# A change to a kernel

A Trainium2 kernel in Tile for eight cores. Each change is traced through the code before it is run; then its result is given, and at the end why.

## The inputs

From the reference program:

~~~python
kernel_name = 'mk_adaln_d1_jaxref_r8_edb1f9'
~~~

The reference program's inputs, by name, type and shape, before any split over the cores:

~~~text
L0_attn_x: bfloat16 [1, 2048, 256]
L0_attn_A_log: bfloat16 [256, 16]
L0_attn_D_param: bfloat16 [256]
L0_attn_x_proj_w: bfloat16 [160, 256]
L0_attn_dt_proj_w: bfloat16 [256, 128]
L0_attn_dt_proj_b: bfloat16 [256]
L0_ffn_gate_w: bfloat16 [704, 256]
L0_ffn_up_w: bfloat16 [704, 256]
L0_ffn_down_w: bfloat16 [256, 704]
L0_ffn_gate_s: bfloat16 [704]
L0_ffn_up_s: bfloat16 [704]
L0_ffn_down_s: bfloat16 [256]
L0_c: bfloat16 [1, 256]
L0_wmod: bfloat16 [256, 1536]
~~~

## The kernel

This version passes the check below.

~~~python
import numpy as np
import concourse.bass as bass
import concourse.tile as tile
from concourse import mybir
from concourse.libnrt import ArmIdentity
from concourse.replica_groups import get_dma_mask_from_physical
DT = mybir.dt
ALU = mybir.AluOpType
AF = mybir.ActivationFunctionType
AX = mybir.AxisListType
F32, BF = DT.float32, DT.bfloat16
NR = 88
EIGHT = ("core_a", "core_b", "hbm")
ALL = [list(range(8))]
def input_shard_spec():
    return {"L0_attn_x": (None, EIGHT, None), "L0_ffn_gate_w": (EIGHT, None), "L0_ffn_up_w": (EIGHT, None),
            "L0_ffn_down_w": (EIGHT, None), "L0_ffn_gate_s": (EIGHT,), "L0_ffn_up_s": (EIGHT,), "L0_ffn_down_s": (EIGHT,)}
def kernel(tc, ins, outs):
    nc = tc.nc
    V, S, P, T, Y = nc.vector, nc.scalar, nc.gpsimd, nc.tensor, nc.sync
    out = outs[0]
    x = ins["L0_attn_x"][0]
    mask_tab = nc.inline_tensor(np.tril(np.ones((8, 8), np.float32), -1), name="mask_tab")
    pid = nc.sync.partition_id()
    with tc.sbuf_pool(name="sb", bufs=1) as sb, tc.psum_pool(name="ps", bufs=1) as ps, \
            tc.tile_pool(name="dr", bufs=1, space=bass.MemoryType.DRAM) as dr:
        def t(shape, dt, name):
            return sb.tile(shape, dt, name=name)
        everyS = t([128, 8, 2], F32, "everyS")
        everyH = [t([128, 8, 16], F32, "everyH%d" % h) for h in range(2)]
        full = [t([128, 8, 256], BF, "full%d" % j) for j in range(2)]
        everyW = t([128, 8, 576], BF, "everyW")
        shared = [everyW[:], everyS[:], everyH[0][:], everyH[1][:], full[0][:], full[1][:]]
        eng = mybir.EngineType
        with tc.manual_schedule(engines={eng.PE, eng.DVE, eng.Activation, eng.Pool, eng.SP}):
            xt = t([128, 2, 256], BF, "xt")
            wmod = t([128, 2, 1536], BF, "wmod")
            ccol = t([128, 2], BF, "ccol")
            dtw = t([128, 2, 128], BF, "dtw")
            xpw = t([128, 256], BF, "xpw")
            bcw = t([32, 256], BF, "bcw")
            alog = t([128, 2, 16], BF, "alog")
            dtb = t([1, 256], BF, "dtb")
            dpar = t([128, 2], BF, "dpar")
            mask = t([128, 8], F32, "mask")
            sc = t([NR, 2], BF, "sc")
            dns = t([32, 1], BF, "dns")
            wn = t([NR, 2, 256], BF, "wn")
            dwn = t([32, 8, 96], BF, "dwn")
            wmg = t([128, 2, 128], BF, "wmg")
            sendW = t([128, 576], BF, "sendW")
            ident = t([128, 128], BF, "ident")
            zeros = t([128, 512], BF, "zeros")
            ones = t([1, 256], BF, "ones")
            mhalf = t([128, 2], F32, "mhalf")
            onec = t([128, 1], F32, "onec")
            epsc = t([128, 1], F32, "epsc")
            cap = t([128, 1], F32, "cap")
            Sp = t([128, 2, 9], F32, "Sp")
            dumo = t([1, 8], F32, "dumo")
            apr = [t([128, 16, 128], F32, "apr%d" % h) for h in range(2)]
            hs = [t([128, 16, 128], BF, "hs%d" % h) for h in range(2)]
            E = [t([128, 16, 130], BF, "E%d" % h) for h in range(2)]
            wa = [t([128, 16, 128], BF, "wa%d" % h) for h in range(2)]
            qq = [t([128, 16, 128], BF, "qq%d" % h) for h in range(2)]
            ae = [t([128, 16, 128], BF, "ae%d" % h) for h in range(2)]
            G = [t([128, 16, 128], BF, "G%d" % h) for h in range(2)]
            ch = [[t([128, 16, 128], BF, "ch%d%d" % (h, j)) for j in range(2)] for h in range(2)]
            ec1 = t([128, 16, 128], BF, "ec1")
            ec0 = [t([128, 8, 128], BF, "ec0%d" % q) for q in range(2)]
            ch10 = [t([128, 8, 128], BF, "ch10%d" % q) for q in range(2)]
            sendH = [t([128, 16], F32, "sendH%d" % h) for h in range(2)]
            hc = [t([128, 16], F32, "hc%d" % h) for h in range(2)]
            hw = [t([128, 16, 8], F32, "hw%d" % h) for h in range(2)]
            dH = t([128, 16, 128], BF, "dH")
            Eh = t([128, 16, 128], BF, "Eh")
            u = t([128, 16, 130], BF, "u")
            W = t([128, 2, 16, 8], F32, "W")
            py = [ps.tile([128, 256], F32, name="py%d" % j, tag="py%d" % j, bufs=1) for j in range(2)]
            def pa():
                return ps.tile([128, 512], F32, name="pa", tag="pa", bufs=3)
            def pb():
                return ps.tile([128, 512], F32, name="pb", tag="pb", bufs=2)
            def pm():
                return ps.tile([128, 512], F32, name="pm", tag="pm", bufs=1)
            def fl(ap):
                return ap.rearrange("p a b -> p (a b)")
            def diag(out_ap, col, n):
                P.affine_select(out=out_ap, in_=col.unsqueeze(2).to_broadcast([128, n, 128]), compare_op=ALU.is_equal,
                                fill=0.0, base=0, pattern=[[0, n], [-1, 128]], channel_multiplier=1)
            V.memset(wmg[:], 0.0)
            V.memset(dwn[:, :, 88:96], 0.0)
            wmv = ins["L0_wmod"].rearrange("(k p) n -> p k n", p=128)
            Y.dma_start(out=xt[:], in_=x.rearrange("(p two) d -> p two d", two=2))
            S.dma_start(out=dtw[:], in_=ins["L0_attn_dt_proj_w"].rearrange("(k p) r -> p k r", p=128))
            P.dma_start(out=alog[:], in_=ins["L0_attn_A_log"].rearrange("(k p) n -> p k n", p=128))
            Y.dma_start(out=ccol[:], in_=ins["L0_c"].rearrange("o (k p) -> p (o k)", p=128))
            Y.dma_start(out=wmod[:, :, 0:512], in_=wmv[:, :, 0:512])
            Y.dma_start(out=xpw[:], in_=ins["L0_attn_x_proj_w"][0:128, :])
            Y.dma_start(out=bcw[:], in_=ins["L0_attn_x_proj_w"][128:160, :])
            Y.dma_start(out=dtb[:], in_=ins["L0_attn_dt_proj_b"][:].unsqueeze(0))
            Y.dma_start(out=wmod[:, :, 512:768], in_=wmv[:, :, 512:768])
            for j, nm in enumerate(("gate", "up")):
                Y.dma_start(out=sc[:, j:j + 1], in_=ins["L0_ffn_%s_s" % nm].rearrange("(p o) -> p o", o=1))
            Y.dma_start(out=wmod[:, :, 768:1280], in_=wmv[:, :, 768:1280])
            Y.dma_start(out=dpar[:], in_=ins["L0_attn_D_param"].rearrange("(k p) -> p k", p=128))
            Y.dma_start(out=dns[:], in_=ins["L0_ffn_down_s"].rearrange("(p o) -> p o", o=1))
            Y.dma_start(out=mask[:], in_=mask_tab[bass.ds(pid, 1), :].to_broadcast([128, 8]))
            V.memset(ident[:], 0.0)
            V.memset(zeros[:], 0.0)
            V.memset(mhalf[:], -0.5)
            V.memset(onec[:], 1.0)
            V.memset(epsc[:], 1e-5)
            V.memset(cap[:], 30.0)
            V.memset(Sp[:], 0.0)
            V.memset(ones[:], 1.0)
            S.preload_act_table_set("natural_log_exp_and_others")
            P.affine_select(out=ident[:], in_=ident[:], compare_op=ALU.not_equal, fill=1.0, base=0,
                            pattern=[[-1, 128]], channel_multiplier=1)
            pidp = nc.gpsimd.partition_id()
            P.dma_start(out=wmg[:, :, 0:32], in_=wmv[:, :, bass.ds(pidp * 32 + 1280, 32)])
            def warm(*sizes):
                p = pm()
                for n in sizes:
                    T.matmul(p[:, 0:n], zeros[:, 0:128], zeros[:, 0:n], start=True, stop=True)
            for j in range(2):
                T.matmul(py[j][:], zeros[:, 0:128], zeros[:, 0:256], start=True, stop=False, skip_group_check=True)
            warm(512, 512, 512, 448)
            st = t([128, 2, 6], F32, "st")
            mv = t([128, 2, 2], F32, "mv")
            ve = t([128, 2], F32, "ve")
            rs = t([128, 2], F32, "rs")
            xn = t([128, 2, 256], BF, "xn")
            sg = t([128, 2], F32, "sg")
            cs = t([128, 2], BF, "cs")
            mod = t([128, 6, 2], F32, "mod")
            Ap = t([128, 2, 16], BF, "Ap")
            dA = [t([128, 16, 128], BF, "dA%d" % h) for h in range(2)]
            def modul(ms, p):
                for i, m in enumerate(ms):
                    for h in range(2):
                        for k in range(2):
                            c0 = m * 256 + h * 128
                            T.matmul(p[:, i * 2 + h:i * 2 + h + 1], wmg[:, k, :] if m == 5 else wmod[:, k, c0:c0 + 128], cs[:, k:k + 1],
                                     start=(k == 0), stop=(k == 1))
                return p
            def modev(p, lo, hi, c):
                V.tensor_copy(out=mod[:, lo:hi, :].rearrange("p a b -> p (a b)"), in_=p[:, lo * 2:hi * 2])
                V.tensor_scalar(out=mod[:, c, :], in0=mod[:, c, :], scalar1=1.0, scalar2=None, op0=ALU.add)
            for j in range(2):
                V.bn_stats(out=st[:, j, :], in_=xt[:, j, :])
            for j in range(2):
                V.bn_aggr(out=mv[:, j, :], in_=st[:, j, :])
            S.activation(out=sg[:], in_=ccol[:], func=AF.Exp, scale=-1.0)
            S.activation(out=ve[:], in_=mv[:, :, 1], func=AF.Ln, bias=epsc[:])
            S.activation(out=rs[:], in_=ve[:], func=AF.Exp, scale=-0.5)
            V.tensor_scalar(out=sg[:], in0=sg[:], scalar1=1.0, scalar2=None, op0=ALU.add)
            V.reciprocal(out=sg[:], in_=sg[:])
            V.tensor_tensor(out=cs[:], in0=sg[:], in1=ccol[:], op=ALU.mult)
            for j in range(2):
                V.tensor_scalar(out=xn[:, j, :], in0=xt[:, j, :], scalar1=mv[:, j, 0:1], scalar2=rs[:, j:j + 1],
                                op0=ALU.subtract, op1=ALU.mult)
            dtwT = t([128, 256], BF, "dtwT")
            pw = ps.tile([128, 2, 128], BF, name="pw", tag="pb", bufs=2)
            for k in range(2):
                T.transpose(pw[:, k, :], dtw[:, k, :], ident[:])
            S.copy(out=dtwT[:], in_=fl(pw[:]))
            warm(512, 320)
            S.activation(out=Ap[:], in_=alog[:], func=AF.Exp)
            diag(dA[0][:], Ap[:, 0, :], 16)
            diag(dA[1][:, 0:4, :], Ap[:, 1, 0:4], 4)
            w2 = t([128, 2, 256], BF, "w2")
            pq = pb()
            for k in range(2):
                T.matmul(pq[:, k * 256:(k + 1) * 256], xpw[:, k * 128:(k + 1) * 128], dtwT[:], start=True, stop=True)
            S.copy(out=fl(w2[:]), in_=pq[:])
            warm(96)
            modev(modul((0, 1), pa()), 0, 2, 1)
            wbc = t([128, 2, 32], BF, "wbc")
            pw2 = ps.tile([128, 2, 32], BF, name="pw2", tag="pb", bufs=2)
            for k in range(2):
                T.transpose(pw2[:, k, :], bcw[:, k * 128:(k + 1) * 128], ident[0:32, 0:32])
            S.copy(out=wbc[:], in_=pw2[:])
            dx = t([128, 2, 256], BF, "dx")
            dxt = t([128, 2, 256], BF, "dxt")
            dsum = t([128, 2, 128], BF, "dsum")
            Sb = t([128, 2, 128], BF, "Sb")
            sendS = t([128, 2], F32, "sendS")
            cbm = t([128, 16], F32, "cbm")
            cb = t([128, 1], F32, "cb")
            dcb = t([128, 128], BF, "dcb")
            dD = t([128, 2, 128], BF, "dD")
            gt = t([128, 2, 2], F32, "gt")
            gm = t([128, 2, 2], F32, "gm")
            dsf = t([32, 1], F32, "dsf")
            ddn = t([32, 32], BF, "ddn")
            z = t([128, 2, 128], BF, "z")
            dga = t([128, 2, 128], BF, "dga")
            mga = t([128, 2, 8], F32, "mga")
            dpg = t([128, 2], F32, "dpg")
            dsc = t([NR, 2, 96], BF, "dsc")
            Sm = t([128, 2, 8], F32, "Sm")
            px = ps.tile([128, 2, 256], BF, name="px", tag="pa", bufs=3)
            for j in range(2):
                for h in range(2):
                    T.transpose(px[:, h, j * 128:(j + 1) * 128], xn[:, j, h * 128:(h + 1) * 128], ident[:])
            pgt = ps.tile([128, 2, 2], F32, name="pgt", tag="pa", bufs=3)
            warm(512, 384)
            modul((2, 5), fl(pgt[:]))
            pd = [pb(), pb()]
            for h in range(2):
                T.matmul(pd[h][:, 0:256], dtb[:, h * 128:(h + 1) * 128], ones[:], start=True, stop=False, skip_group_check=True)
            hT = t([128, 2, 256], BF, "hT")
            V.tensor_scalar(out=hT[:, 0, :], in0=px[:, 0, :], scalar1=mod[:, 1, 0:1], scalar2=mod[:, 0, 0:1],
                            op0=ALU.mult, op1=ALU.add)
            V.tensor_scalar(out=hT[:, 1, :], in0=px[:, 1, :], scalar1=mod[:, 1, 1:2], scalar2=mod[:, 0, 1:2],
                            op0=ALU.mult, op1=ALU.add)
            for k in range(2):
                for h in range(2):
                    T.matmul(pd[h][:, 0:256], w2[:, k, h * 128:(h + 1) * 128], hT[:, k, :], start=False, stop=(k == 1), skip_group_check=True)
            pbt = pm()
            for j in range(2):
                for k in range(2):
                    T.matmul(pbt[:, j * 32:(j + 1) * 32], hT[:, k, j * 128:(j + 1) * 128], wbc[:, k, :],
                             start=(k == 0), stop=(k == 1))
            bct = t([128, 2, 32], BF, "bct")
            pcc = pa()
            for k in range(2):
                T.matmul(pcc[0:16, 0:256], wbc[:, k, 16:32], hT[:, k, :], start=(k == 0), stop=(k == 1))
            spt = [t([128, 256], F32, "spt%d" % h) for h in range(2)]
            dl = t([128, 2, 256], BF, "dl")
            S.activation(out=spt[0][:], in_=pd[0][:, 0:256], func=AF.Relu, scale=-1.0, bias=cap[:])
            S.activation(out=spt[0][:], in_=spt[0][:], func=AF.Exp, scale=-1.0, bias=cap[:])
            S.activation(out=spt[0][:], in_=spt[0][:], func=AF.Ln, bias=onec[:])
            V.tensor_scalar(out=spt[1][:], in0=pd[1][:, 0:256], scalar1=30.0, scalar2=None, op0=ALU.min)
            S.activation(out=spt[1][:], in_=spt[1][:], func=AF.Exp)
            S.activation(out=spt[1][:], in_=spt[1][:], func=AF.Ln, bias=onec[:])
            V.tensor_copy(out=fl(bct[:]), in_=pbt[:, 0:64])
            V.tensor_scalar(out=gt[:], in0=pgt[:], scalar1=0.0, scalar2=2.0, op0=ALU.is_ge, op1=ALU.mult)
            V.tensor_copy(out=gm[:], in_=pgt[:])
            V.tensor_scalar(out=dsc[:, 0, :], in0=ident[0:NR, 0:96], scalar1=sc[:, 0:1], scalar2=None, op0=ALU.mult)
            V.scalar_tensor_tensor(out=gm[:], in0=gm[:], scalar=-1.0, in1=gm[:], op0=ALU.mult, op1=ALU.max)
            V.tensor_scalar(out=dsc[:, 1, :], in0=ident[0:NR, 0:96], scalar1=sc[:, 1:2], scalar2=None, op0=ALU.mult)
            V.tensor_scalar(out=gm[:], in0=gm[:], scalar1=0.25, scalar2=None, op0=ALU.max)
            V.scalar_tensor_tensor(out=gt[:], in0=gt[:], scalar=-1.0, in1=gm[:], op0=ALU.add, op1=ALU.mult)
            V.tensor_tensor(out=cbm[:], in0=bct[:, 0, 0:16], in1=bct[:, 0, 16:32], op=ALU.mult)
            def softplus(h):
                V.tensor_tensor(out=dl[:, h, :], in0=spt[h][:], in1=pd[h][:, 0:256], op=ALU.max)
            cc16 = t([16, 256], BF, "cc16")
            M = [t([128, 16, 128], BF, "M%d" % j) for j in range(2)]
            for q in range(2):
                for j in (1, 0):
                    diag(M[j][:, q * 4:q * 4 + 4, :], bct[:, j, q * 4:q * 4 + 4], 4)
            with tc.collective(replica_groups=ALL, shared_outs=shared, sems=6) as cc:
                def bcast(i, dst, srcap, acq):
                    cc.remote_dma_broadcast_einops(dst, srcap, remote_sem=cc.sems[i], repeat="R p f -> S p R f")
                    cc.wait_inc(cc.sems[i], 16, acquire=[acq])
                def A1(g):
                    h, ns = g // 4, slice((g % 4) * 4, (g % 4) * 4 + 4)
                    pe = pa()
                    T.matmul(pe[:], dl[:, h, 128:256], fl(dA[h][:, ns, :]), start=True, stop=True)
                    S.activation(out=fl(wa[h][:, ns, :]), in_=pe[:], func=AF.Exp, scale=-1.0)
                def A2(g):
                    h, ns = g // 4, slice((g % 4) * 4, (g % 4) * 4 + 4)
                    pe = pa()
                    for n in range(4):
                        T.matmul(pe[:, n * 128:(n + 1) * 128], dA[h][:, (g % 4) * 4 + n, :], dsum[:, h, :], start=True, stop=True)
                    S.activation(out=apr[h][:, ns, 1:128], in_=pe[:].rearrange("p (n k) -> p n k", n=4)[:, :, 1:128], func=AF.Exp, scale=-1.0)
                def Q(g):
                    h, ns = g // 4, slice((g % 4) * 4, (g % 4) * 4 + 4)
                    V.tensor_tensor(out=qq[h][:, ns, :], in0=wa[h][:, ns, :],
                                    in1=dxt[:, 0:1, h * 128:(h + 1) * 128].to_broadcast([128, 4, 128]), op=ALU.mult)
                pps = {}
                def PPa(g):
                    h, ns = g // 4, slice((g % 4) * 4, (g % 4) * 4 + 4)
                    pp = pps[g] = pb()
                    T.matmul(pp[:], dxt[:, 1, h * 128:(h + 1) * 128], fl(M[1][:, ns, :]), start=True, stop=False, skip_group_check=True)
                def PPb(g):
                    h, pp = g // 4, pps[g]
                    for n in range(4):
                        m = (g % 4) * 4 + n
                        T.matmul(pp[:, n * 128:(n + 1) * 128], qq[h][:, m, :], M[0][:, m, :], start=False, stop=(n == 3), skip_group_check=True)
                def PP(g):
                    PPa(g)
                    PPb(g)
                def SC(g):
                    h, ns = g // 4, slice((g % 4) * 4, (g % 4) * 4 + 4)
                    V.tensor_tensor_scan(out=fl(hs[h][:, ns, :]), data0=fl(apr[h][:, ns, :]), data1=pps[g][:],
                                         initial=0.0, op0=ALU.mult, op1=ALU.add)
                def P2x(g, rhs, o):
                    pe = pa()
                    for n in range(4):
                        T.matmul(pe[:, n * 128:(n + 1) * 128], dA[g // 4][:, (g % 4) * 4 + n, :], rhs, start=True, stop=True)
                    S.activation(out=o, in_=pe[:].rearrange("p (n k) -> p n k", n=4), func=AF.Exp, scale=-1.0)
                def P2a(g):
                    h, ns = g // 4, slice((g % 4) * 4, (g % 4) * 4 + 4)
                    P2x(g, dl[:, h, 0:128], ae[h][:, ns, :])
                def P2b(g):
                    h, ns = g // 4, slice((g % 4) * 4, (g % 4) * 4 + 4)
                    P2x(g, Sb[:, h, :], E[h][:, ns, 1:129])
                def mul(e, o, a, b, n0, n1):
                    e.tensor_tensor(out=o[:, n0:n1, :], in0=a[:, n0:n1, :], in1=b[:, n0:n1, :], op=ALU.mult)
                CR = t([128, 16, 256], BF, "CR")
                Co, Ce = CR[:, :, 128:256], CR[:, :, 0:128]
                def mG(e, h, n0, n1):
                    mul(e, G[h], ae[h], Ce, n0, n1)
                def mCH(h, j):
                    if h:
                        mul(V, ch[1][1], hs[1], Co, 0, 16)
                    elif j:
                        mul(V, ch[0][1], u[:, :, 1:129], Co, 0, 16)
                    else:
                        mul(V, ch[0][0], u[:, :, 0:128], G[0], 0, 16)
                def last_ch(q):
                    a = slice(q * 8, q * 8 + 8)
                    V.tensor_tensor(out=ch10[q][:, :, 1:128], in0=hs[1][:, a, 0:127], in1=G[1][:, a, 1:128], op=ALU.mult)
                def last_ec(q):
                    a = slice(q * 8, q * 8 + 8)
                    V.tensor_tensor(out=ec0[q][:], in0=E[1][:, a, 0:128], in1=G[1][:, a, :], op=ALU.mult)
                def weigh(h):
                    V.tensor_tensor(out=hw[h][:], in0=W[:, h], in1=everyH[h][:].rearrange("p j n -> p n j"), op=ALU.mult)
                def carry(h):
                    V.tensor_reduce(out=hc[h][:], in_=hw[h][:], op=ALU.add, axis=AX.X)
                def DX(h):
                    V.tensor_tensor(out=dx[:, h, :], in0=dl[:, h, :], in1=hT[:, h, :], op=ALU.mult)
                    V.tensor_tensor(out=dsum[:, h, :], in0=dl[:, h, 0:128], in1=dl[:, h, 128:256], op=ALU.add)
                def DXT(h):
                    pdx = ps.tile([128, 2, 128], BF, name="pdx%d" % h, tag="pm", bufs=1)
                    for j in range(2):
                        T.transpose(pdx[:, j, :], dx[:, h, j * 128:(j + 1) * 128], ident[:])
                    V.tensor_copy(out=dxt[:, :, h * 128:(h + 1) * 128], in_=pdx[:])
                def SB(h):
                    V.tensor_tensor_scan(out=Sb[:, h, :], data0=dsum[:, h, :], data1=zeros[:, 0:128], initial=0.0, op0=ALU.add, op1=ALU.add)
                cdr = dr.tile([16, 256], BF, name="cdr")
                softplus(0)
                A1(0)
                DX(0)
                softplus(1)
                DXT(0)
                A2(0)
                PPa(0)
                A1(1)
                A2(1)
                Q(0)
                PPb(0)
                V.tensor_copy(out=cc16[:], in_=pcc[0:16, 0:256])
                Y.dma_start(out=cdr[:], in_=cc16[:])
                Y.dma_start(out=CR[:], in_=cdr[:].unsqueeze(0).to_broadcast([128, 16, 256]))
                for j, nm in enumerate(("gate", "up")):
                    Y.dma_start(out=wn[:, j, :], in_=ins["L0_ffn_%s_w" % nm][:, :])
                Y.dma_start(out=dwn[:, :, 0:88], in_=ins["L0_ffn_down_w"].rearrange("p (r c) -> p r c", r=8))
                V.tensor_reduce(out=cb[:], in_=cbm[:], op=ALU.add, axis=AX.X)
                for h in range(2):
                    P.memset(apr[h][:, :, 0:1], 0.0)
                    P.memset(E[h][:, :, 0:1], 1.0)
                    P.memset(ch10[h][:, :, 0:1], 0.0)
                SC(0)
                DX(1)
                PPa(1)
                Q(1)
                PPb(1)
                DXT(1)
                A1(2)
                A2(2)
                SB(0)
                SB(1)
                V.tensor_copy(out=sendS[:], in_=Sb[:, :, 127])
                bcast(0, everyS[:], sendS[:], everyS[:])
                diag(M[1][:, 8:16, :], bct[:, 1, 8:16], 8)
                diag(M[0][:, 8:16, :], bct[:, 0, 8:16], 8)
                diag(dA[1][:, 4:8, :], Ap[:, 1, 4:8], 4)
                diag(dA[1][:, 8:16, :], Ap[:, 1, 8:16], 8)
                SC(1)
                Q(2)
                PP(2)
                A1(3)
                A2(3)
                diag(dga[:], gt[:, 0, :], 2)
                P.tensor_tensor(out=Sm[:], in0=everyS[:].rearrange("p j h -> p h j"), in1=mask[:].unsqueeze(1).to_broadcast([128, 2, 8]), op=ALU.mult)
                P.tensor_tensor(out=dpg[:], in0=gt[:, 0, :], in1=dpar[:], op=ALU.mult)
                P.tensor_tensor(out=dsf[:], in0=gt[0:32, 1, 0:1], in1=dns[:], op=ALU.mult)
                P.tensor_tensor(out=mga[:], in0=mask[:].unsqueeze(1).to_broadcast([128, 2, 8]), in1=gt[:, 0, :].unsqueeze(2).to_broadcast([128, 2, 8]), op=ALU.mult)
                diag(dD[:], dpg[:], 2)
                diag(dcb[:].unsqueeze(1), cb[:], 1)
                P2a(0)
                A1(4)
                A2(4)
                Q(3)
                PP(3)
                SC(2)
                P2a(1)
                mG(P, 0, 0, 4)
                for h in range(2):
                    V.tensor_tensor_scan(out=Sp[:, h, 7::-1], data0=Sm[:, h, ::-1], data1=zeros[:, 0:8], initial=0.0, op0=ALU.add, op1=ALU.add)
                A1(5)
                A2(5)
                V.tensor_scalar(out=ddn[:], in0=ident[0:32, 0:32], scalar1=dsf[:], scalar2=None, op0=ALU.mult)
                Q(4)
                PP(4)
                SC(3)
                P.tensor_copy(out=sendH[0][:], in_=hs[0][:, :, 127])
                for h in range(2):
                    P.tensor_tensor(out=W[:, h], in0=Ap[:, h, :].unsqueeze(2).to_broadcast([128, 16, 8]),
                                    in1=Sp[:, h, 1:9].unsqueeze(1).to_broadcast([128, 16, 8]), op=ALU.mult)
                bcast(1, everyH[0][:], sendH[0][:], everyH[0][:])
                mG(P, 0, 4, 8)
                P2a(2)
                A1(6)
                A2(6)
                S.activation(out=W[:], in_=W[:], func=AF.Exp, scale=-1.0)
                for h in range(2):
                    P.tensor_tensor(out=W[:, h], in0=W[:, h], in1=(mga[:, 1:2, :] if h else mask[:].unsqueeze(1)).to_broadcast([128, 16, 8]), op=ALU.mult)
                mG(P, 0, 8, 12)
                Q(5)
                PP(5)
                SC(4)
                P2a(3)
                mG(P, 0, 12, 16)
                A1(7)
                A2(7)
                Q(6)
                PP(6)
                SC(5)
                P2b(0)
                P2b(1)
                Q(7)
                PP(7)
                weigh(0)
                SC(6)
                carry(0)
                P2b(2)
                P2b(3)
                def eh(a, b):
                    P.tensor_tensor(out=Eh[:, a:b, :], in0=E[0][:, a:b, 1:129], in1=hc[0][:, a:b].unsqueeze(2).to_broadcast([128, b - a, 128]), op=ALU.mult)
                eh(4, 8)
                SC(7)
                P.tensor_copy(out=sendH[1][:], in_=hs[1][:, :, 127])
                bcast(2, everyH[1][:], sendH[1][:], everyH[1][:])
                eh(8, 12)
                eh(12, 16)
                P.tensor_copy(out=u[:, :, 0:1], in_=hc[0][:].unsqueeze(2))
                for g in range(4, 8):
                    P2b(g)
                pw3 = pb()
                for j in range(2):
                    for k in range(2):
                        c0 = (j * 2 + k) * 96
                        T.matmul(pw3[:, c0:c0 + 96], wn[:, j, k * 128:(k + 1) * 128], dsc[:, j, :], start=True, stop=True)
                svw = sendW[:].rearrange("p (c q) -> p c q", c=16)
                S.copy(out=svw[:, :, 0:24].rearrange("p c (jk a) -> p jk c a", a=6), in_=pw3[:, 0:384].rearrange("p (jk c a) -> p jk c a", jk=4, c=16))
                pw4 = pb()
                for a in range(6):
                    T.matmul(pw4[:, a * 32:a * 32 + 32], fl(dwn[:])[:, a::6], ddn[:], start=True, stop=True)
                S.copy(out=svw[:, :, 24:36].rearrange("p c (a e) -> p a c e", a=6), in_=pw4[:, 0:192].rearrange("p (a c e) -> p a c e", a=6, c=16))
                P2a(4)
                P2a(5)
                for j in range(2):
                    for h in range(2):
                        T.matmul(py[j][:, h * 128:(h + 1) * 128], hT[:, h, j * 128:(j + 1) * 128], dD[:, h, :], start=False, stop=False, skip_group_check=True)
                for j in range(2):
                    T.matmul(py[j][:], ident[:], xt[:, j, :], start=False, stop=False, skip_group_check=True)
                def ysum(h, j, a, rhs, last=False, n0=0, cnt=16):
                    for n in range(cnt):
                        T.matmul(py[j][:, h * 128:(h + 1) * 128], a[:, n, :], rhs[:, h, :] if rhs is dga else rhs[:, n0 + n, :], start=False,
                                 stop=(last and n == cnt - 1), skip_group_check=True)
                bcast(5, everyW[:], sendW[:], everyW[:])
                mCH(1, 1)
                ysum(1, 1, ch[1][1], dga)
                for n in range(4):
                    V.tensor_scalar(out=Eh[:, n, :], in0=E[0][:, n, 1:129], scalar1=hc[0][:, n:n + 1], scalar2=None, op0=ALU.mult)
                weigh(1)
                carry(1)
                V.tensor_tensor(out=u[:, :, 1:129], in0=hs[0][:], in1=Eh[:], op=ALU.add)
                diag(dH[:, 4:8, :], hc[1][:, 4:8], 4)
                diag(dH[:, 8:16, :], hc[1][:, 8:16], 8)
                for n in range(4):
                    S.activation(out=dH[:, n, :], in_=ident[:], func=AF.Copy, scale=hc[1][:, n:n + 1])
                P2a(6)
                P2a(7)
                pmo = ps.tile([128, 2, 2], F32, name="pmo", tag="pb", bufs=2)
                modul((3, 4), fl(pmo[:]))
                S.copy(out=mod[:, 3, :], in_=pmo[:, 0, :])
                S.activation(out=mod[:, 4, :], in_=pmo[:, 1, :], func=AF.Identity, bias=onec[:])
                pz = pm()
                for h in range(2):
                    T.matmul(pz[:, h * 128:(h + 1) * 128], dxt[:, 0, h * 128:(h + 1) * 128], dcb[:], start=True, stop=True)
                S.copy(out=fl(z[:]), in_=pz[:, 0:256])
                S.activation(out=dumo[:, 3:4], in_=z[0:1, 0, 0:1], func=AF.Silu)
                for h in range(2):
                    T.matmul(py[0][:, h * 128:(h + 1) * 128], z[:, h, :], dga[:, h, :], start=False, stop=False, skip_group_check=True)
                warm(512, 512)
                for a in (0, 4, 8):
                    mG(P, 1, a, a + 4)
                mCH(0, 1)
                ysum(0, 1, ch[0][1], dga)
                mul(V, ec1, E[1][:, :, 1:129], Co, 0, 16)
                ysum(1, 1, ec1, dH, True)
                mCH(0, 0)
                ysum(0, 0, ch[0][0], dga)
                x1 = t([128, 2, 256], F32, "x1")
                st2 = t([128, 2, 6], F32, "st2")
                mv2 = t([128, 2, 2], F32, "mv2")
                rs2 = t([128, 2], F32, "rs2")
                xn2 = [t([128, 256], BF, "xn2%d" % j) for j in range(2)]
                h2 = [[t([128, 128], BF, "h2%d%d" % (j, h)) for h in range(2)] for j in range(2)]
                sil = t([128, 2, 6, 128], BF, "sil")
                hd = t([128, 2, 6, 128], BF, "hd")
                res = t([128, 2, 256], BF, "res")
                ov = out[0].rearrange("(r p two) d -> p r two d", r=8, two=2)
                def x1stat(j):
                    V.bn_stats(out=st2[:, j, :], in_=py[j][:])
                    V.bn_aggr(out=mv2[:, j, :], in_=st2[:, j, :])
                    V.tensor_scalar(out=rs2[:, j:j + 1], in0=mv2[:, j, 1:2], scalar1=1e-5, scalar2=None, op0=ALU.add)
                    P.tensor_tensor(out=rs2[:, j:j + 1], in0=rs2[:, j:j + 1], in1=mhalf[:, 0:1], op=ALU.pow)
                def xnorm(j):
                    V.tensor_scalar(out=xn2[j][:], in0=py[j][:], scalar1=mv2[:, j, 0:1], scalar2=rs2[:, j:j + 1],
                                    op0=ALU.subtract, op1=ALU.mult)
                sq = t([128, 4], F32, "sq")
                scr = t([128, 256], BF, "scr")
                def act_norm():
                    nmu, ssq, nmr = sq[:, 1:2], sq[:, 2:3], sq[:, 3:4]
                    S.activation(out=x1[:, 1, :], in_=py[1][:], func=AF.Copy, accum_out=sq[:, 0:1])
                    P.tensor_scalar(out=nmu, in0=sq[:, 0:1], scalar1=-1.0 / 256, scalar2=None, op0=ALU.mult)
                    S.activation(out=scr[:], in_=x1[:, 1, :], func=AF.Square, bias=nmu, accum_out=ssq)
                    P.tensor_scalar(out=ssq, in0=ssq, scalar1=1.0 / 256, scalar2=1e-5, op0=ALU.mult, op1=ALU.add)
                    P.tensor_tensor(out=rs2[:, 1:2], in0=ssq, in1=mhalf[:, 0:1], op=ALU.pow)
                    P.tensor_tensor(out=nmr, in0=nmu, in1=rs2[:, 1:2], op=ALU.mult)
                    S.activation(out=xn2[1][:], in_=x1[:, 1, :], func=AF.Identity, scale=rs2[:, 1:2], bias=nmr)
                def hrows(j):
                    pt = [ps.tile([128, 128], BF, name="pt%d" % h, tag=tg, bufs=b) for h, (tg, b) in enumerate((("pb", 2), ("pm", 1)))]
                    for h in range(2):
                        T.transpose(pt[h][:], xn2[j][:, h * 128:(h + 1) * 128], ident[:])
                    return pt
                def hmod(j, pt):
                    S.activation(out=h2[j][0][:], in_=pt[0][:], func=AF.Identity, scale=mod[:, 4, 0:1], bias=mod[:, 3, 0:1])
                    if j:
                        S.activation(out=h2[j][1][:], in_=pt[1][:], func=AF.Identity, scale=mod[:, 4, 1:2], bias=mod[:, 3, 1:2])
                    else:
                        V.tensor_scalar(out=h2[j][1][:], in0=pt[1][:], scalar1=mod[:, 4, 1:2], scalar2=mod[:, 3, 1:2],
                                        op0=ALU.mult, op1=ALU.add)
                def x1copy(j):
                    S.copy(out=x1[:, j, :], in_=py[j][:])
                pgs = {}
                def GUmm(j, a, b, pg):
                    w = (b - a) * 128
                    pgs[j, a] = pg
                    for it in range(a, b):
                        for g_ in range(2):
                            c0 = g_ * w + (it - a) * 128
                            for k in range(2):
                                T.matmul(pg[:, c0:c0 + 128], fl(everyW[:])[:, (g_ * 2 + k) * 6 + it::36], h2[j][k][:], start=(k == 0), stop=(k == 1))
                def GUact(j, a, b):
                    S.activation(out=fl(sil[:, j, a:b, :]), in_=pgs[j, a][:, 0:(b - a) * 128], func=AF.Silu)
                def GU(j, a, b, pg=None):
                    GUmm(j, a, b, pg or pa())
                    GUact(j, a, b)
                def HD(j, a, b):
                    w = (b - a) * 128
                    V.tensor_tensor(out=fl(hd[:, j, a:b, :]), in0=fl(sil[:, j, a:b, :]), in1=pgs[j, a][:, w:2 * w], op=ALU.mult)
                pos = {}
                def DN(j, a, b):
                    if a == 0:
                        pos[j] = pb()
                    for it in range(a, b):
                        T.matmul(pos[j][:, 0:256].rearrange("p (rc e) -> p rc e", e=2), hd[:, j, it, :],
                                 everyW[:].rearrange("p r (c q) -> p (r c) q", q=36)[:, :, 24 + it * 2:26 + it * 2], start=(it == 0), stop=(it == 5))
                def RES(j):
                    V.tensor_tensor(out=res[:, j, :], in0=pos[j][:, 0:256], in1=x1[:, j, :], op=ALU.add)
                def FIN(j):
                    sem = cc.sems[4 - j]
                    for arm in tc.SwitchCoreId([eng.Pool, eng.SP], n=512):
                        chip = [ArmIdentity(arm // 8 * 8 + k, n=512) for k in range(8)]
                        to = next(c for c in chip if c.logical % 8 == 0).pa
                        masks = [get_dma_mask_from_physical(c.pa.phys, to.phys) for c in chip]
                        r = arm.logical % 8
                        cc.remote_dma(full[j][:, r, :], res[:, j, :], remote_sem=sem, pid=to.pnc, routing_id=to.rid,
                                      dma_engine_mask=masks[arm % 8])
                        if r == 0:
                            cc.wait_inc(sem, sum(bin(m).count("1") for m in masks), acquire=[full[j][:]])
                            Y.dma_start(out=ov[:, :, j, :], in_=full[j][:])
                V.tensor_tensor(out=G[1][:, 12:16, :], in0=ae[1][:, 12:16, :], in1=Ce[:, 12:16, :], op=ALU.mult)
                act_norm()
                last_ch(0)
                ysum(1, 0, ch10[0], dga, cnt=8)
                last_ch(1)
                ysum(1, 0, ch10[1], dga, cnt=8)
                last_ec(0)
                ysum(1, 0, ec0[0], dH, cnt=8)
                last_ec(1)
                ysum(1, 0, ec0[1], dH, True, n0=8, cnt=8)
                pt1 = hrows(1)
                hmod(1, pt1)
                x1stat(0)
                GU(1, 0, 2)
                GU(1, 2, 4)
                xnorm(0)
                HD(1, 0, 2)
                pt0 = ps.tile([128, 128], BF, name="pt0", tag="pb", bufs=2), ps.tile([128, 128], BF, name="pt1", tag="pm", bufs=1)
                g3 = pa()
                GUmm(1, 4, 6, g3)
                for h in range(2):
                    T.transpose(pt0[h][:], xn2[0][:, h * 128:(h + 1) * 128], ident[:])
                hmod(0, pt0)
                GUact(1, 4, 6)
                x1copy(0)
                HD(1, 2, 4)
                HD(1, 4, 6)
                GU(0, 0, 2)
                GU(0, 2, 4)
                DN(1, 0, 6)
                HD(0, 0, 2)
                GU(0, 4, 5)
                GU(0, 5, 6, py[1])
                HD(0, 2, 4)
                RES(1)
                FIN(1)
                DN(0, 0, 4)
                HD(0, 4, 5)
                DN(0, 4, 5)
                HD(0, 5, 6)
                DN(0, 5, 6)
                RES(0)
                FIN(0)
~~~

## The check

Each version is built for the chip and then run in the instruction-level simulator with its race detector on. The run must end, and the outputs must be finite and agree with the reference within bounds. A version can fail by a data race, a semaphore race, a deadlock, NaN or inf, wrong values, a read of memory that it has not written, or a refusal by the build. The simulator fills memory that was never written with NaN and refuses most reads of bytes that still belong to an earlier tile. Tile gives a tile its slot at its first write; tiles of one tag take their slots in the order in which the code first writes them, while other ready work may be reordered; a deadlock over slots is found when the kernel is built. The race detector takes semaphore waits and drains, with what follows from them, as order. Queue order serves between TensorE's matmuls and transposes, except in the row-tile case below; on another engine it does not order a compute instruction's write after an earlier compute instruction's read, whatever the distance. It also counts as data races, when nothing orders them, two engines on one PSUM bank and 32-partition quadrant, reads included; two matmuls from different row tiles of one tiling mode into one bank and quadrant; and two Pool instructions in which different Q7 cores both read or both write the same 16 partitions, the cores being counted from each operand's start partition. A wait on an engine's compute instruction covers its earlier compute instructions. Most reads of SBUF or PSUM bytes last written under another tensor's name are refused, padding included.

## Change 1, to the kernel above

~~~diff
--- before.py
+++ after.py
@@ -55,7 +55,6 @@
             mhalf = t([128, 2], F32, "mhalf")
             onec = t([128, 1], F32, "onec")
             epsc = t([128, 1], F32, "epsc")
-            cap = t([128, 1], F32, "cap")
             Sp = t([128, 2, 9], F32, "Sp")
             dumo = t([1, 8], F32, "dumo")
             apr = [t([128, 16, 128], F32, "apr%d" % h) for h in range(2)]
@@ -111,7 +110,6 @@
             V.memset(mhalf[:], -0.5)
             V.memset(onec[:], 1.0)
             V.memset(epsc[:], 1e-5)
-            V.memset(cap[:], 30.0)
             V.memset(Sp[:], 0.0)
             V.memset(ones[:], 1.0)
             S.preload_act_table_set("natural_log_exp_and_others")
@@ -170,12 +168,11 @@
             diag(dA[0][:], Ap[:, 0, :], 16)
             diag(dA[1][:, 0:4, :], Ap[:, 1, 0:4], 4)
             w2 = t([128, 2, 256], BF, "w2")
+            modev(modul((0, 1), pa()), 0, 2, 1)
             pq = pb()
             for k in range(2):
                 T.matmul(pq[:, k * 256:(k + 1) * 256], xpw[:, k * 128:(k + 1) * 128], dtwT[:], start=True, stop=True)
             S.copy(out=fl(w2[:]), in_=pq[:])
-            warm(96)
-            modev(modul((0, 1), pa()), 0, 2, 1)
             wbc = t([128, 2, 32], BF, "wbc")
             pw2 = ps.tile([128, 2, 32], BF, name="pw2", tag="pb", bufs=2)
             for k in range(2):
@@ -204,12 +201,12 @@
             for j in range(2):
                 for h in range(2):
                     T.transpose(px[:, h, j * 128:(j + 1) * 128], xn[:, j, h * 128:(h + 1) * 128], ident[:])
+            pd = [pb(), pb()]
+            for h in range(2):
+                T.matmul(pd[h][:, 0:256], dtb[:, h * 128:(h + 1) * 128], ones[:], start=True, stop=False, skip_group_check=True)
             pgt = ps.tile([128, 2, 2], F32, name="pgt", tag="pa", bufs=3)
             warm(512, 384)
             modul((2, 5), fl(pgt[:]))
-            pd = [pb(), pb()]
-            for h in range(2):
-                T.matmul(pd[h][:, 0:256], dtb[:, h * 128:(h + 1) * 128], ones[:], start=True, stop=False, skip_group_check=True)
             hT = t([128, 2, 256], BF, "hT")
             V.tensor_scalar(out=hT[:, 0, :], in0=px[:, 0, :], scalar1=mod[:, 1, 0:1], scalar2=mod[:, 0, 0:1],
                             op0=ALU.mult, op1=ALU.add)
@@ -227,26 +224,19 @@
             pcc = pa()
             for k in range(2):
                 T.matmul(pcc[0:16, 0:256], wbc[:, k, 16:32], hT[:, k, :], start=(k == 0), stop=(k == 1))
+            cc16 = t([16, 256], BF, "cc16")
             spt = [t([128, 256], F32, "spt%d" % h) for h in range(2)]
             dl = t([128, 2, 256], BF, "dl")
-            S.activation(out=spt[0][:], in_=pd[0][:, 0:256], func=AF.Relu, scale=-1.0, bias=cap[:])
-            S.activation(out=spt[0][:], in_=spt[0][:], func=AF.Exp, scale=-1.0, bias=cap[:])
-            S.activation(out=spt[0][:], in_=spt[0][:], func=AF.Ln, bias=onec[:])
-            V.tensor_scalar(out=spt[1][:], in0=pd[1][:, 0:256], scalar1=30.0, scalar2=None, op0=ALU.min)
-            S.activation(out=spt[1][:], in_=spt[1][:], func=AF.Exp)
-            S.activation(out=spt[1][:], in_=spt[1][:], func=AF.Ln, bias=onec[:])
+            for h in range(2):
+                V.tensor_scalar(out=spt[h][:], in0=pd[h][:, 0:256], scalar1=30.0, scalar2=None, op0=ALU.min)
+                S.activation(out=spt[h][:], in_=spt[h][:], func=AF.Exp)
+                S.activation(out=spt[h][:], in_=spt[h][:], func=AF.Ln, bias=1.0)
             V.tensor_copy(out=fl(bct[:]), in_=pbt[:, 0:64])
+            V.tensor_copy(out=cc16[:], in_=pcc[0:16, 0:256])
             V.tensor_scalar(out=gt[:], in0=pgt[:], scalar1=0.0, scalar2=2.0, op0=ALU.is_ge, op1=ALU.mult)
             V.tensor_copy(out=gm[:], in_=pgt[:])
-            V.tensor_scalar(out=dsc[:, 0, :], in0=ident[0:NR, 0:96], scalar1=sc[:, 0:1], scalar2=None, op0=ALU.mult)
-            V.scalar_tensor_tensor(out=gm[:], in0=gm[:], scalar=-1.0, in1=gm[:], op0=ALU.mult, op1=ALU.max)
-            V.tensor_scalar(out=dsc[:, 1, :], in0=ident[0:NR, 0:96], scalar1=sc[:, 1:2], scalar2=None, op0=ALU.mult)
-            V.tensor_scalar(out=gm[:], in0=gm[:], scalar1=0.25, scalar2=None, op0=ALU.max)
-            V.scalar_tensor_tensor(out=gt[:], in0=gt[:], scalar=-1.0, in1=gm[:], op0=ALU.add, op1=ALU.mult)
-            V.tensor_tensor(out=cbm[:], in0=bct[:, 0, 0:16], in1=bct[:, 0, 16:32], op=ALU.mult)
             def softplus(h):
                 V.tensor_tensor(out=dl[:, h, :], in0=spt[h][:], in1=pd[h][:, 0:256], op=ALU.max)
-            cc16 = t([16, 256], BF, "cc16")
             M = [t([128, 16, 128], BF, "M%d" % j) for j in range(2)]
             for q in range(2):
                 for j in (1, 0):
@@ -332,8 +322,14 @@
                 def SB(h):
                     V.tensor_tensor_scan(out=Sb[:, h, :], data0=dsum[:, h, :], data1=zeros[:, 0:128], initial=0.0, op0=ALU.add, op1=ALU.add)
                 cdr = dr.tile([16, 256], BF, name="cdr")
+                Y.dma_start(out=cdr[:], in_=cc16[:])
+                Y.dma_start(out=CR[:], in_=cdr[:].unsqueeze(0).to_broadcast([128, 16, 256]))
+                for j, nm in enumerate(("gate", "up")):
+                    Y.dma_start(out=wn[:, j, :], in_=ins["L0_ffn_%s_w" % nm][:, :])
+                Y.dma_start(out=dwn[:, :, 0:88], in_=ins["L0_ffn_down_w"].rearrange("p (r c) -> p r c", r=8))
                 softplus(0)
                 A1(0)
+                V.tensor_tensor(out=cbm[:], in0=bct[:, 0, 0:16], in1=bct[:, 0, 16:32], op=ALU.mult)
                 DX(0)
                 softplus(1)
                 DXT(0)
@@ -341,39 +337,38 @@
                 PPa(0)
                 A1(1)
                 A2(1)
+                V.scalar_tensor_tensor(out=gm[:], in0=gm[:], scalar=-1.0, in1=gm[:], op0=ALU.mult, op1=ALU.max)
+                V.tensor_reduce(out=cb[:], in_=cbm[:], op=ALU.add, axis=AX.X)
                 Q(0)
                 PPb(0)
-                V.tensor_copy(out=cc16[:], in_=pcc[0:16, 0:256])
-                Y.dma_start(out=cdr[:], in_=cc16[:])
-                Y.dma_start(out=CR[:], in_=cdr[:].unsqueeze(0).to_broadcast([128, 16, 256]))
-                for j, nm in enumerate(("gate", "up")):
-                    Y.dma_start(out=wn[:, j, :], in_=ins["L0_ffn_%s_w" % nm][:, :])
-                Y.dma_start(out=dwn[:, :, 0:88], in_=ins["L0_ffn_down_w"].rearrange("p (r c) -> p r c", r=8))
-                V.tensor_reduce(out=cb[:], in_=cbm[:], op=ALU.add, axis=AX.X)
+                A1(2)
+                PPa(1)
+                V.tensor_scalar(out=gm[:], in0=gm[:], scalar1=0.25, scalar2=None, op0=ALU.max)
+                V.tensor_scalar(out=dsc[:, 0, :], in0=ident[0:NR, 0:96], scalar1=sc[:, 0:1], scalar2=None, op0=ALU.mult)
+                V.scalar_tensor_tensor(out=gt[:], in0=gt[:], scalar=-1.0, in1=gm[:], op0=ALU.add, op1=ALU.mult)
+                V.tensor_scalar(out=dsc[:, 1, :], in0=ident[0:NR, 0:96], scalar1=sc[:, 1:2], scalar2=None, op0=ALU.mult)
+                SC(0)
                 for h in range(2):
                     P.memset(apr[h][:, :, 0:1], 0.0)
                     P.memset(E[h][:, :, 0:1], 1.0)
                     P.memset(ch10[h][:, :, 0:1], 0.0)
-                SC(0)
-                DX(1)
-                PPa(1)
                 Q(1)
                 PPb(1)
-                DXT(1)
-                A1(2)
+                DX(1)
                 A2(2)
                 SB(0)
+                DXT(1)
                 SB(1)
+                A1(3)
+                Q(2)
                 V.tensor_copy(out=sendS[:], in_=Sb[:, :, 127])
-                bcast(0, everyS[:], sendS[:], everyS[:])
+                SC(1)
+                PP(2)
                 diag(M[1][:, 8:16, :], bct[:, 1, 8:16], 8)
                 diag(M[0][:, 8:16, :], bct[:, 0, 8:16], 8)
+                bcast(0, everyS[:], sendS[:], everyS[:])
                 diag(dA[1][:, 4:8, :], Ap[:, 1, 4:8], 4)
                 diag(dA[1][:, 8:16, :], Ap[:, 1, 8:16], 8)
-                SC(1)
-                Q(2)
-                PP(2)
-                A1(3)
                 A2(3)
                 diag(dga[:], gt[:, 0, :], 2)
                 P.tensor_tensor(out=Sm[:], in0=everyS[:].rearrange("p j h -> p h j"), in1=mask[:].unsqueeze(1).to_broadcast([128, 2, 8]), op=ALU.mult)
~~~

### Trace

1. Hunks in the diff's order.
 - `cap` tile and its `V.memset(cap[:], 30.0)`: removed.
 - `modev(modul((0, 1), pa()), 0, 2, 1)` moves ahead of `pq`; `warm(96)` (tag pm) goes.
 - `pd` (two pb tiles) and its bias matmuls move ahead of `pgt` (pa) and `warm(512, 384)`.
 - `cc16` is declared earlier; `spt[0]` takes the min/Exp/Ln form of `spt[1]`, with `bias=1.0`; the `cc16` copy from `pcc` moves up; five DVE lines on `dsc`, `gm`, `gt` and one on `cbm` move down.
 - DMAs into `cdr`, `CR`, `wn`, `dwn` move ahead of `softplus(0)`; `cbm` follows `A1(0)`.
 - Main stream: `gm`, `cb`, `dsc`, `gt` lines interleave; `A1(2)` and `PPa(1)` move up; `SC(0)` now stands above the `P.memset` loop; `DX(1)`, `DXT(1)`, `A1(3)`, `Q(2)`, `SC(1)` shift; `PP(2)` now stands above the two `diag(M[..][:, 8:16, :])` lines; `bcast(0)` follows those.

2. Does a reader of `cap` survive? Both readers were the Relu and Exp activations on `spt[0]`, deleted in the same diff. The replacement clamps at 30, so Exp gives about 1e13 and Ln of 1 + 1e13 is finite; `softplus` then takes the max with `pd[h]`, as `spt[1]` already did. `bias=1.0` as an immediate: the Trainium skill's ScalarE page gives scale and bias as immediates or per-partition pointers. How the builder turns the number into an operand is not printed, so nothing is decided against it here.

3. pb slots, two in number: `pw` s0, `pq` s1, `pw2` s0, `pd[0]` s1, `pd[1]` s0. `pd[0]` needs `S.copy(out=fl(w2[:]), in_=pq[:])` and `pd[1]` needs the copy into `wbc`; both stand before the new place on the Activation queue and depend only on earlier TensorE work. Then `PPa(0)` takes s1 after `softplus(0)` and the `spt` minimum, and `PPa(1)` takes s0 after `softplus(1)`. Both of those DVE lines come well before. `PP(2)` takes s1 again after `SC(0)`, which precedes it. No cycle appears on pb.

4. pa slots, three: `modul((0, 1))` a0, `px` a1, `pgt` a2, `pcc` a0, `A1(0)` a1, `A2(0)` a0, `A1(1)` a2, `A2(1)` a1, `A1(2)` a0. `pcc` waits for `modev`; `A1(0)` waits for the two `hT` lines; `A2(0)` waits for the `cc16` copy, which now runs earlier than before; `A1(1)` waits for the `gt` and `gm` copies of `pgt`, which stay in their place. The later ones are released by Activation reads alone. pm: `pbt` is freed by the `bct` copy before `DXT(0)`. The moves put no slot's release behind its taker.

5. The moved `gm`, `gt`, `dsc`, `cbm`, `cb` lines. Order is now: copy of `gm`, absolute value, max with 0.25, then `gt` from `gm`. That chain is unchanged in sequence. `cbm` precedes the reduction into `cb`; `dsc` is first read at `pw3`; `gt` is first read by Pool at `diag(dga[:], gt[:, 0, :], 2)`. All writers precede their readers in the text, so Tile sees the dependencies.

6. The early DMAs. `cdr` is loaded from `cc16`, whose copy from `pcc` is now above; `CR` is loaded from `cdr` afterwards and is declared before it. `dwn[:, :, 88:96]` was zeroed at the top and the DMA fills 0:88. Each byte has its writer.

7. `SC(0)` at its new place. It is
 `V.tensor_tensor_scan(out=fl(hs[h][:, ns, :]), data0=fl(apr[h][:, ns, :]), data1=pps[g][:], ...)`
 with h = 0, ns = 0:4, so it reads `apr[0][:, 0:4, 0:128]`, 512 elements per partition. Who wrote those? `A2(0)` writes `apr[h][:, ns, 1:128]`, that is columns 1 to 127 for n = 0..3. Column 0, four elements per partition, has one writer: `P.memset(apr[h][:, :, 0:1], 0.0)`. In the new text that loop follows `SC(0)`. Could the Pool memset run first anyway, its queue being free? Dependencies come from the order of the code: the memset is a later write over an earlier read, so Tile makes it wait for `SC(0)`. The read is therefore always first. No earlier line touches column 0; `apr` is declared with `bufs=1` and its own name. The four elements are unwritten and hold the simulator's NaN fill.

8. What the read does: state = `data0 * state + data1`. At element 0 it is NaN × 0.0 + data, which is NaN, and every one of the following 511 products carries it. A finite result is not possible. So the fault shows as a read of never-written memory, with NaN in `hs[0]` as its consequence.

9. `SC(1)` stands after the memset loop, so its column 0 for n = 4..7 is zeroed; `A2(1)` fills the rest. That one closes.

10. `PP(2)` at its new place. `PPa(2)` has ns = 8:12 and multiplies by `fl(M[1][:, 8:12, :])`; `PPb(2)` reads `M[0][:, 8..11, :]`. The earlier loop `for q in range(2)` writes `M[j][:, q*4:q*4+4, :]`, which is 0:4 and 4:8 only. The writers of 8:16, `diag(M[1][:, 8:16, :], ...)` and `diag(M[0][:, 8:16, :], ...)`, now follow `PP(2)`. By the same reasoning as in step 7 they are ordered behind the matmuls. This is a second read of unwritten SBUF, of whole 128-column blocks on all 128 partitions, and it comes later than the first.

11. Remaining moves. `Q(2)` reads `wa[0][:, 8:12, :]` from `A1(2)` above and `dxt` block 0 from `DXT(0)`. `A1(3)` reads `dA[0]`, complete. `sendS` is written before `bcast(0)`, which still precedes the `Sm` line that reads `everyS`. `DXT(1)` follows `DX(1)`. `Q(1)` reads `wa[0][:, 4:8, :]` from `A1(1)`. These have their writers.

12. Ranking. The slot orders close, and nothing printed makes the build refuse; the float bias is the one operand left open. The read in `SC(0)` of `apr[0][:, 0:4, 0]` is certain on every schedule and comes first; the `M[..][:, 8:12, :]` read by `PP(2)` repeats the same kind of fault. The forecast is a failure on a read of memory not yet written, with NaN as the symptom that would follow if the read itself were let through.

Verdict before the run: it reads memory that it has not written, or goes out of bounds (chance of passing: 3 in 100).

### Result

The version read memory that it had not written, or went out of bounds.

~~~text
concourse.bass_interp.WorkerFailure: Worker process crashed during simulation: 1 (exit code 1), 2 (exit code 1), 3 (exit code 1), 4 (exit code 1), 5 (exit code 1), 6 (exit code 1), 7 (exit code 1), 8 (exit code 1)
Worker 1 raised RuntimeError: Attempt to read data for sbuf tensor apr0_136 (id: 36) accessed memory that's partially uninitialized
(The other workers' errors are in this exception's `raised`, and on stderr.)
~~~

## Trying a fix

Step 7 found it: worker 1's `apr0_136` (id: 36) is `apr[0]`, and its "partially uninitialized" bytes are the column 0 that step names. Step 10 names the same slip in `M`. A repair must put both sets of Pool writers ahead of their readers.

~~~diff
--- before.py
+++ after.py
@@ -348,9 +348,9 @@
                 V.scalar_tensor_tensor(out=gt[:], in0=gt[:], scalar=-1.0, in1=gm[:], op0=ALU.add, op1=ALU.mult)
                 V.tensor_scalar(out=dsc[:, 1, :], in0=ident[0:NR, 0:96], scalar1=sc[:, 1:2], scalar2=None, op0=ALU.mult)
-                SC(0)
                 for h in range(2):
                     P.memset(apr[h][:, :, 0:1], 0.0)
                     P.memset(E[h][:, :, 0:1], 1.0)
                     P.memset(ch10[h][:, :, 0:1], 0.0)
+                SC(0)
                 Q(1)
                 PPb(1)
@@ -364,7 +364,7 @@
                 V.tensor_copy(out=sendS[:], in_=Sb[:, :, 127])
                 SC(1)
-                PP(2)
                 diag(M[1][:, 8:16, :], bct[:, 1, 8:16], 8)
                 diag(M[0][:, 8:16, :], bct[:, 0, 8:16], 8)
+                PP(2)
                 bcast(0, everyS[:], sendS[:], everyS[:])
                 diag(dA[1][:, 4:8, :], Ap[:, 1, 4:8], 4)
~~~

`SC(0)` now waits for the zeros in column 0, and `PP(2)` for the diagonal blocks 8:16. Each engine's own order stays as in the failing version, so the PSUM slot order is unchanged. The Pool writers depend on neither `SC(0)` nor `PP(2)`, so the reversed edges close no cycle. A race or unwritten read beyond the first stop could still show, but the other moved lines have their writers above them. A pass is expected. Chance of passing: 89 in 100.

The patched version passed the check.

The run confirms that both reads now have their writers, though no run tested either hunk alone, and the patched version was not run on a chip. The patch cures the fault and keeps each engine's own order. It gives up the change's early text places of `SC(0)` and `PP(2)`. The memset loop could also stand higher (not run), beside the first `diag(M[j]...)` loop, since its zeros and ones need no input.

## Why change 1 failed

Tile orders dependent accesses as the code writes them, so a write placed below a read of the same bytes waits for that read. Before the change the memset loop stood above `SC(0)`, which protected it.

The results on a chip could be wrong too (not run). Column 0 must be zero to cut the recurrence between one n and the next; leftover bytes other than zero would carry the state of n = 0 into n = 1 and on.

The trace in hindsight. Step 7 decided the case, and the message bears it out. Its question whether the Pool memset could still run first is settled by the failure. Step 10's second fault is real in the code but no run shows it by itself; the patched version does not have it. Step 2's open doubt on `bias=1.0` closes for the build and simulator, since the patch leaves that line alone and the run passes. The slot orders of steps 3 and 4 close, and the patch leaves them alone.

To carry over. When a reader is moved up or a writer is moved down in a Tile kernel, check that every byte of the slice that is read, border columns included, has a writer above the read in the text; a later memset is ordered behind the read.
